# A change to a kernel

A Trainium2 kernel in raw Bass. Each change is traced through the code before it is run; then its result is given, and at the end why.

## The inputs

From the reference program:

~~~python
kernel_name = 'mk_gnn_resnorm_d2_gnn_r32_8f750e'
~~~

The reference program's inputs, by name, type and shape:

~~~text
x: float32 [3125, 64]
src: int32 [103125]
dst: int32 [103125]
L0_gnn_Wl: float32 [3, 64, 64]
L0_gnn_Wr: float32 [3, 64, 64]
L0_gnn_b: float32 [3, 64]
L1_gnn_Wi: float32 [128, 64]
L1_gnn_bi: float32 [128]
L1_gnn_Wq: float32 [4, 128, 128]
L1_gnn_bq: float32 [4, 128]
L1_gnn_Wk: float32 [4, 128, 128]
L1_gnn_bk: float32 [4, 128]
L1_gnn_Wv: float32 [4, 128, 128]
L1_gnn_bv: float32 [4, 128]
L1_gnn_Ws: float32 [4, 128, 128]
L1_gnn_bs: float32 [4, 128]
L1_gnn_Wbeta: float32 [4, 1, 384]
L1_gnn_ln_g: float32 [4, 128]
L1_gnn_ln_b: float32 [4, 128]
L1_gnn_W1: float32 [4, 512, 128]
L1_gnn_b1: float32 [4, 512]
L1_gnn_W2: float32 [4, 128, 512]
L1_gnn_b2: float32 [4, 128]
L1_gnn_Wo: float32 [64, 128]
L1_gnn_bo: float32 [64]
~~~

## The kernel

This version passes the check below. Parts that the changes do not touch are left out, as marked.

~~~python
from contextlib import ExitStack
import concourse.bass as bass
from concourse import mybir
ALU = mybir.AluOpType
ACT = mybir.ActivationFunctionType
AX = mybir.AxisListType
F32 = mybir.dt.float32
BF16 = mybir.dt.bfloat16
I32 = mybir.dt.int32
P = 128
DEBUG = False
def build(nc, t_in, out, dbg=None):
    N, D = t_in["x"].shape
    E = t_in["src"].shape[0]
    HID = t_in["wqkvs"].shape[1]
    LS, LT = t_in["wlr"].shape[0], t_in["wqkvs"].shape[0]
    FF = t_in["w1t"].shape[2]
    HEADS = 8
    DH = HID // HEADS
    VW = DH + 1
    KV = HID + HEADS * VW
    FC = FF // P
    T = -(-N // P)
    NP = T * P
    LAST = N - (T - 1) * P
    DUMMY = NP
    CH = 8
    CH_LOG = 3
    NB = 4
    GMAX = 2 * T + E // CH + NB
    EJ = -(-E // P)
    EL = E - (P - 1) * EJ
    JB = next(j for j in range(32, 0, -1) if EJ % (2 * j) == 0)
    DEG_CLAMP = 4095.0
    NEG = -1.0e30
    ZW = 512
    Z_STORES = 16 * (3 + -(-((E + CH) // ZW) // P))
    G = next(g for g in (5, 4, 3, 2, 1) if T % g == 0)
    LAG = G + 2
    SS = 64
    SC = SS // CH
    LO = 32
    HI = NP // LO
    PAIRS = -(-T // 2)
    Q = 32
    W_LOADS = 16 * (2 + LT + 2 + 1 + 6 + 2)
    ctx = ExitStack()
    with ctx:
        def sb(name, shape, dt=F32):
            return ctx.enter_context(nc.sbuf_tensor(name, shape, dt))
        def ps(name):
            return ctx.enter_context(nc.psum_tensor(name, [P, 512], F32))
        def sem(name):
            return ctx.enter_context(nc.semaphore(name))
        def dram(name, shape, dt=F32):
            return nc.dram_tensor(name, shape, dt, kind="Internal").ap()
        src_run = dram("src_run", (2 * E + CH + P,), I32)
        natural = dram("natural", (3, 64 * 64))
        posrec = dram("posrec", (NP, 4), I32)
        slot_ids = dram("slot_ids", (GMAX + NB, P, CH), I32)
        xtab = dram("xtab", (NP + 1, D))
        kvtab = dram("kvtab", (NP + 1, KV))
# ... lines 63 to 88 left out
        dnext = pool_b[:, 4 * EJ:5 * EJ].bitcast(I32)
        src_i = pool_b[:, 5 * EJ:6 * EJ].bitcast(I32)
        s_a, s_b, s_m, s_n = (pool_a[:, P * i:P * i + P] for i in range(4))
        s_at, s_bt = (pool_a[0:64, P * i:P * i + P] for i in (4, 5))
        s_next = pool_a[0:64, 6 * P:6 * P + 64]
        s_before = pool_a[:, 7 * P:8 * P]
        s_col = pool_a[:, 8 * P:8 * P + 8]
        s_place = pool_a[:, 8 * P + 8:8 * P + 9].bitcast(I32)
        s_src = pool_a[:, 8 * P + 9:8 * P + 10].bitcast(I32)
        disorder = sb("disorder", [P, 2])
        hot_hi = [pool_a[:, JB * 32 * u:JB * 32 * (u + 1)].bitcast(BF16).rearrange("p (j c) -> p j c", c=64) for u in range(2)]
        hot_lo = [pool_a[:, JB * 32 * (2 + u):JB * 32 * (3 + u)].bitcast(BF16).rearrange("p (j c) -> p j c", c=64) for u in range(2)]
        keys_bc = pool_a[:, 0:NP]
        greater = pool_a[:, NP:2 * NP]
        deg_nat = sb("deg_nat", [64, 64])
        off_nat = sb("off_nat", [64, 64])
        key_nat = sb("key_nat", [64, 64])
        rowsum = sb("rowsum", [64, 2])
        nat_row = pool_a[0:T, 2 * NP:2 * NP + 3 * P].rearrange("t (c p) -> t c p", c=3)
        nat_col = sb("nat_col", [P, 3, T])
        rank_f = sb("rank_f", [P, T])
        rank_i = sb("rank_i", [P, T], I32)
        rec = sb("rec", [P, T, 4], I32)
        run_at = sb("run_at", [P, 1])
        run_i = sb("run_i", [P, NB, 1], I32)
        raw = sb("raw", [P, NB, CH], I32)
        left = sb("left", [P, 1])
        valid = sb("valid", [P, CH])
        rawf = sb("rawf", [P, CH])
        ids_out = sb("ids_out", [P, NB, CH], I32)
        ids = sb("ids", [P, NB, CH], I32)
        xs = pool_a[:, 0:NB * CH * D].rearrange("p (u s d) -> p u s d", u=NB, s=CH)
        kv = pool_a[:, :].rearrange("p (u s d) -> p u s d", u=NB, s=CH)
        xp = pool_b[:, 0:T * D].rearrange("p (t d) -> p t d", d=D)
        kvn = pool_b[:, :].rearrange("p (t d) -> p t d", d=KV)
        x0 = sb("x0", [P, T, D])
        prod = sb("prod", [P, CH, HID])
        sage_work = prod[:, :, :].rearrange("p s d -> p (s d)")
        cat, catT = sage_work[:, 0:P], sage_work[:, P:2 * P]
        agg, part = (sage_work[:, 2 * P + i * D:2 * P + (i + 1) * D] for i in range(2))
        wlr, bl_bc = (sage_work[:, 2 * P + (2 + i * LS) * D:2 * P + (2 + (i + 1) * LS) * D].rearrange("p (l d) -> p l d", d=D)
                      for i in range(2))
        floors = sb("floors", [P, LS])
        wi = sb("wi", [D, HID])
        wqkvs = sb("wqkvs", [P, LT + 1, 4 * HID])
        w1 = sb("w1", [P, FF])
        w2 = sb("w2", [P, LT, FC, HID])
        bi_bc = sb("bi_bc", [P, HID])
        ones_row = sb("ones_row", [1, P])
        bqkvs_row = sb("bqkvs_row", [1, LT + 1, 4 * HID])
        b2_row = sb("b2_row", [1, LT, HID])
        wbeta_bc = sb("wbeta_bc", [P, LT, 3 * HID])
        lng_bc = sb("lng_bc", [P, LT, HID])
        lnb_bc = sb("lnb_bc", [P, LT, HID])
        b1_row = sb("b1_row", [LT * FC, P])
        b1_all = sb("b1_all", [P, LT * FC])
        b1 = sb("b1", [P, FC])
        arena = sb("arena", [P, 3, T, HID])
        h_all = arena[:, 0, :, :]
        q_all = arena[:, 1, :, :]
        r_all = arena[:, 2, :, :]
        y_all = arena[:, 0, :, 0:D]
        q_t = sb("q_t", [P, HID])
        empty = sb("empty", [P, CH])
        score = sb("score", [P, HEADS, CH + 1])
        top = sb("top", [P, HEADS])
        delta = sb("delta", [P, 2, HEADS, CH + 1])
        expo = sb("expo", [P, 2, HEADS, CH + 1])
        wv = sb("wv", [P, 2, CH + 1, HEADS * VW])
        acc = sb("acc", [P, G, HEADS * VW])
        rden = sb("rden", [P, G, HEADS])
        tri = sb("tri", [P, G, 3, HID])
        gate = sb("gate", [P, 4, G])
        y = sb("y", [P, G, HID])
        stats = sb("stats", [P, T, 6])
        mv = sb("mv", [P, T, 2])
        std = sb("std", [P, T])
        rstd = sb("rstd", [P, T])
        h1 = sb("h1", [P, G, HID])
        hs = sb("hs", [P, G, HID])
        turned_work = sb("turned_work", [P, 2 * G * P + 2 * FC * P])
        h1T = turned_work[:, 0:G * P]
        hT = turned_work[:, G * P:2 * G * P]
        gT = turned_work[:, 2 * G * P:].rearrange("p (u c k) -> p u c k", u=2, c=FC)
        triw = sb("triw", [P, G, 3 * HID])
        NC = G
        free_a = arena[:, :, :, :].rearrange("p a t d -> p (a t d)")
        def half(base, at, n):
            return base[:, at:at + n // 2].bitcast(BF16)
        cw = P * LO // 2
        in_a = 3 * T * HID // cw
        where = [(free_a, i * cw) for i in range(in_a)] + [(pool_a, 5 * LO * D // 2 + i * cw) for i in range(NC - in_a)]
        cnt = [half(space, at, P * LO)[0:HI, :].rearrange("a (d b) -> a d b", b=LO) for space, at in where[:NC]]
        xnat = pool_a[0:HI, 0:LO * D].rearrange("a (b f) -> a b f", b=LO)
        x3 = half(pool_a, LO * D, LO * 3 * D)[0:HI, :].rearrange("a (b c f) -> a b c f", b=LO, c=3)
        slot_f = pool_a[:, 0:T * SS].rearrange("p (t s) -> p t s", s=SS)
        slot_v = pool_a[:, T * SS:2 * T * SS].rearrange("p (t s) -> p t s", s=SS)
        raw64 = pool_a[:, 2 * T * SS:3 * T * SS].bitcast(I32).rearrange("p (t s) -> p t s", s=SS)
        slot_i = pool_a[:, 3 * T * SS:4 * T * SS].bitcast(I32).rearrange("p (t s) -> p t s", s=SS)
        a_at = 0
        halves = free_a[:, a_at:a_at + 2 * 2 * PAIRS * SS].rearrange("p (c t s) -> p c t s", c=2, s=SS)
        a_at += 2 * 2 * PAIRS * SS
# ... lines 191 to 198 left out
        SL = (T * SS + (NB - 1) * CH)
# ... lines 200 to 209 left out
        names = """const_pool const_dve dst_free dst_ld src_ld zero_st hot_ready hot_used hist_done
            pre_ready pre_done nat_ready nat_st nat_ld nat_ldb nat_turned rec_ready rec_st pos_ld deg_ready degT_done
            cnt_ready base_done meta_ready run_ready raw_in ids_ready ids_stored xgath
            x_ready x_st w_ld w_free catp catt catc mm_done y_free
            out_ready out_st past_wait ones_ready b1_done b1_used w1_ld kv_ready kv_st d_ready e_done z_ready z_done var_ready std_done h1_ready h1_turned h1T_ready f1_done g_done f2_done hs_ready hs_turned hT_ready proj_done x1_ready x1_turned xT_ready hi_done hi_ready gelu_done fvar_ready fstd_done h_saved w_ready sum_done acc_saved o_done
            raw64_ld lists_ready lists_st halves_ready halves_turned halvesT_ready halvesT_saved hot2_ready hot2_used
            next_ld src_i_ld disorder_ready disorder_done s_hot s_turned s_copied s_product s_placed s_stored
            cq_ready counts_st xnat_ld x3_ready big_done dbg_s""".split()
        S = {n: sem(n) for n in names}
        raw_ld = [sem(f"raw_ld{u}") for u in range(NB)]
        ids_st = [sem(f"ids_st{u}") for u in range(NB)]
        SG, TR = [([sem(f"{w}_ids_ld{u}") for u in range(NB)], [sem(f"{w}_rows_ld{u}") for u in range(NB)],
# ... lines 222 to 224 left out
        def base(eng, t):
            return eng.value_load(meta[0:1, bass.ds(t, 1)], min_val=0, max_val=GMAX)
        def disordered(eng):
            return eng.value_load(meta[0:1, 30:31], min_val=0, max_val=E)
        def chunk_total(eng):
            return eng.value_load(meta[0:1, T:T + 1], min_val=NB, max_val=GMAX)
        def wait_count(eng, semaphore, count):
            eng.wait_ge(semaphore, count)
            eng.sem_inc(S["past_wait"], 1)
        def whole_chunks(eng):
            return eng.value_load(meta[0:1, 31:32], min_val=NB, max_val=GMAX)
        def has_upper(eng, g, u, whole):
            middle = eng.value_load(ids[0:1, u, CH // 2:CH // 2 + 1], min_val=0, max_val=DUMMY)
            return (DUMMY - middle) * GMAX + whole > g
        def column(i):
            return p_f2[i % 2][:, i // 2 * P:(i // 2 + 1) * P]
        block = ctx.enter_context(nc.Block())
        @block.sync
        def _(sp):
# ... lines 244 to 261 left out
            sp.dma_start(xtab[N:NP + 1, :], zeros[0:NP + 1 - N, 0:D]).then_inc(S["zero_st"], 16)
            sp.dma_start(kvtab[DUMMY:DUMMY + 1, :], zeros[0:1, 0:KV]).then_inc(S["zero_st"], 16)
            sp.dma_start(wlr[:, :, :], t_in["wlr"].rearrange("l k n -> k l n")).then_inc(S["w_ld"], 16)
            sp.dma_start(wqkvs[:, 0:LT, :], t_in["wqkvs"].rearrange("l k n -> k l n")).then_inc(S["w_ld"], 16)
# ... lines 266 to 276 left out
            sp.dma_start(bi_bc[:, :], t_in["bi"].partition_broadcast(P)).then_inc(S["w_ld"], 16)
            sp.wait_ge(S["nat_ready"], 1)
            for i, t in enumerate((key_nat, off_nat, deg_nat)):
                sp.dma_start(natural[i, :].rearrange("(a b) -> a b", b=64), t[:, :]).then_inc(S["nat_st"], 16)
            sp.wait_ge(S["nat_st"], 48)
            sp.dma_start(keys_bc, natural[0:1, 0:NP].partition_broadcast(P)).then_inc(S["nat_ldb"], 16)
            for i in range(3):
                sp.dma_start(nat_row[:, i, :], natural[i, 0:NP].rearrange("(t p) -> t p", p=P)).then_inc(S["nat_ld"], 16)
            sp.wait_ge(S["rec_st"], 16 * T)
            sp.dma_start(posn[:, :, :], posrec.rearrange("(t p) c -> p t c", p=P)).then_inc(S["pos_ld"], 16)
            sp.wait_ge(S["meta_ready"], 1)
            total = chunk_total(sp)
            def feed(sems, layers, before=None, halves=False):
                ids_ld, rows_ld, chunk_done, gathered = sems
                sp.sem_inc(chunk_done, NB)
                whole = whole_chunks(sp)
                landed = [sp.alloc_register(f"landed{u}") for u in range(NB)] if halves else None
                for reg in landed or ():
                    sp.reg_mov(reg, 0)
                def pass_on(g, u, k):
                    if halves:
                        wait_count(sp, ids_ld[u], 16 * k)
                        sp.reg_add(landed[u], landed[u], 16 * (CH // 2))
                        with sp.If(has_upper(sp, g, u, whole)):
                            sp.reg_add(landed[u], landed[u], 16 * (CH // 2))
                        wait_count(sp, rows_ld[u], landed[u])
                    else:
                        wait_count(sp, rows_ld[u], 16 * CH * k)
                    sp.sem_inc(gathered, 1)
                with sp.Fori(0, layers) as layer:
                    if before:
                        before(layer)
                    with sp.Fori(0, total, NB) as g:
                        q = layer * total + g
                        k = q // NB
                        for u in range(NB):
                            wait_count(sp, chunk_done, q + (u + 1))
                            sp.dma_start(ids[:, u, :], slot_ids[bass.ds(g + u, 1), :, :].rearrange("a p s -> (a p) s")).then_inc(ids_ld[u], 16)
                            if u >= 2:
                                pass_on(g + (u - 2), u - 2, k + 1)
                            else:
                                with sp.If(g > 0):
                                    pass_on(g + (u - 2), u + NB - 2, k)
                    for u in range(NB - 2, NB):
                        pass_on(total + (u - NB), u, (layer + 1) * total // NB)
            def lists_by_chunk():
                with sp.Fori(0, total, NB) as g:
                    k = g // NB
                    for u in range(NB):
                        wait_count(sp, raw_ld[u], 16 * k + 16)
                        sp.sem_inc(S["raw_in"], 1)
                        wait_count(sp, S["ids_ready"], g + (u + 1))
                        sp.dma_start(slot_ids[bass.ds(g + u, 1), :, :].rearrange("a p s -> (a p) s"), ids_out[:, u, :]).then_inc(ids_st[u], 16)
                    for u in range(NB):
                        wait_count(sp, ids_st[u], 16 * k + 16)
                    sp.sem_inc(S["ids_stored"], NB)
            def lists_and_counts():
                sp.wait_ge(S["lists_ready"], 1)
                with sp.Fori(0, T) as t:
                    lo = base(sp, t)
                    with sp.Fori(lo, base(sp, t + 1)) as g:
                        at = (t * SS + (g - lo) * CH).with_bounds(min_val=0, max_val=SL - CH)
                        sp.dma_start(slot_ids[bass.ds(g, 1), :, :].rearrange("a p s -> (a p) s"), slot_list[:, bass.ds(at, CH)]).then_inc(S["lists_st"], 16)
                with sp.Fori(0, PAIRS) as k:
                    for v in range(4):
                        wait_count(sp, S["cq_ready"], 4 * k + (v + 3))
                        sp.dma_start(counts[bass.ds(2 * k, 2), :, v * Q * LO:(v + 1) * Q * LO].rearrange("c a f -> a c f"), cq[:, v % 2, :, :]).then_inc(cq_st[v % 2], 16)
                for v in range(2):
                    sp.wait_ge(cq_st[v], 16 * 2 * PAIRS)
                wait_count(sp, S["lists_st"], total * 16)
            def counts_in():
                with sp.Fori(0, LS) as layer:
                    with sp.If(layer > 0):
                        wait_count(sp, S["x_st"], layer * (16 * T))
                        wait_count(sp, S["mm_done"], layer * T)
                    sp.dma_start(xnat.rearrange("a b f -> a (b f)"), xtab[0:NP, :].rearrange("(a b) f -> a (b f)", b=LO)).then_inc(S["xnat_ld"], 16)
                    load_counts(layer)
            def load_counts(layer):
                with sp.Fori(0, T // G) as j:
                    for i in range(G):
                        n = layer * T + j * G + i
                        wait_count(sp, S["big_done"], n + 1)
                        sp.dma_start(cnt[i].rearrange("a d b -> a (d b)"), counts[bass.ds(j * G + i, 1), :, :].rearrange("c a f -> (c a) f")).then_inc(cnt_ld[i], 16)
# ... lines 360 to 366 left out
            def load_w1(layer):
                wait_count(sp, S["f1_done"], layer * T + (LAG + 1))
                sp.dma_start(w1[:, :], t_in["w1t"][bass.ds(layer, 1), :, :].rearrange("a k n -> (a k) n")).then_inc(S["w1_ld"], 16)
# ... lines 370 to 372 left out
        def _(pool):
# ... lines 374 to 390 left out
            def run_by_chunk():
                with pool.Fori(0, total, NB) as g:
                    for u in range(NB):
                        wait_count(pool, S["run_ready"], g + (u + 1))
                        pool.indirect_dma_start(raw[:, u, :], None, runs,
                                                bass.IndirectOffsetOnAxis(ap=run_i[:, u, :], axis=0)).then_inc(raw_ld[u], 16)
            def gather_all_slots(sems, layer, table, rows):
                ids_ld, rows_ld = sems[0:2]
                with pool.Fori(0, total, NB) as g:
                    k = (layer * total + g) // NB
                    for u in range(NB):
                        wait_count(pool, ids_ld[u], 16 * k + 16)
                        for s in range(CH):
                            pool.indirect_dma_start(rows[:, u, s, :], None, table,
                                                    bass.IndirectOffsetOnAxis(ap=ids[:, u, s:s + 1], axis=0)).then_inc(rows_ld[u], 16)
            landed = [pool.alloc_register(f"landed{u}") for u in range(NB)]
            for reg in landed:
                pool.reg_mov(reg, 0)
            def gather(sems, layer, table, rows):
                ids_ld, rows_ld = sems[0:2]
                whole = whole_chunks(pool)
                with pool.Fori(0, total, NB) as g:
                    k = (layer * total + g) // NB
                    for u in range(NB):
                        wait_count(pool, ids_ld[u], 16 * k + 16)
                        for s in range(CH // 2):
                            pool.indirect_dma_start(rows[:, u, s, :], None, table,
                                                    bass.IndirectOffsetOnAxis(ap=ids[:, u, s:s + 1], axis=0)).then_inc(rows_ld[u], 16)
                        pool.reg_add(landed[u], landed[u], 16 * (CH // 2))
                        with pool.If(has_upper(pool, g + u, u, whole)):
                            for s in range(CH // 2, CH):
                                pool.indirect_dma_start(rows[:, u, s, :], None, table,
                                                        bass.IndirectOffsetOnAxis(ap=ids[:, u, s:s + 1], axis=0)).then_inc(rows_ld[u], 16)
                            pool.reg_add(landed[u], landed[u], 16 * (CH - CH // 2))
            def all_read(sems, layer):
                for u in range(NB):
                    wait_count(pool, sems[1][u], 16 * CH * ((layer + 1) * total // NB))
            def store(table, rows, ready, stored, count):
                for t in range(T):
                    wait_count(pool, ready, count * T + (t + 1))
                    pool.indirect_dma_start(table, bass.IndirectOffsetOnAxis(ap=posn[:, t, 0:1], axis=0),
                                            rows[:, t, :], None).then_inc(stored, 16)
                wait_count(pool, stored, count * (16 * T) + 16 * T)
# ... lines 434 to 454 left out
            with pool.Fori(0, LT - 1) as layer:
                gather(TR, layer, kvtab, kv)
                for u in range(NB):
                    wait_count(pool, TR[1][u], landed[u])
                store(kvtab, kvn, S["kv_ready"], S["kv_st"], layer + 1)
            gather(TR, LT - 1, kvtab, kv)
            for t in range(T):
                pool.wait_ge(S["out_ready"], t + 1)
# ... lines 463 to 466 left out
        def _(dve):
# ... lines 468 to 475 left out
            dve.wait_ge(S["const_pool"], 4)
            nc.vector.tensor_scalar(ident[:, :], diff_i[:, :], 0.0, None, ALU.is_equal)
            nc.vector.tensor_scalar(upper[:, :], diff_i[:, :], 0.0, None, ALU.is_gt)
            nc.vector.tensor_copy(iota64[:, :], iota64_i[:, :])
# ... lines 480 to 506 left out
            nc.vector.tensor_copy(deg_nat[:, :], p_hist[0:64, 0:64])
            nc.vector.tensor_reduce(rowsum[:, 0:1], p_hist[0:64, 0:64], AX.X, ALU.add).then_inc(S["pre_ready"], 1)
            dve.drain()
            nc.vector.tensor_scalar(key_nat[:, :], deg_nat[:, :], DEG_CLAMP, 4096.0, ALU.min, ALU.mult)
# ... lines 511 to 516 left out
            dve.drain()
            nc.vector.tensor_tensor(off_nat[:, :], off_nat[:, :], deg_nat[:, :], ALU.subtract).then_inc(S["nat_ready"], 1)
            dve.wait_ge(S["nat_ldb"], 16)
            dve.wait_ge(S["nat_turned"], 3)
# ... lines 521 to 558 left out
            def mask_by_chunk():
                with dve.Fori(0, T) as t:
                    dve.drain()
                    nc.vector.tensor_copy(left[:, :], deg_pos[:, bass.ds(t, 1)])
                    with dve.Fori(base(dve, t), base(dve, t + 1)) as g:
# ... lines 564 to 572 left out
                        dve.drain()
                        nc.vector.tensor_scalar(ids_out[:, bass.ds(u, 1), :], rawf[:, :], float(DUMMY), None, ALU.add).then_inc(S["ids_ready"], 1)
            def sage_output(t, layer):
                wait_count(dve, S["mm_done"], layer * T + t + 1)
                nc.vector.tensor_tensor(part[:, :], p_y[:, 0:D], bl_bc[:, bass.ds(layer, 1), :], ALU.add)
                dve.drain()
                nc.vector.tensor_scalar(xp[:, bass.ds(t, 1), :], part[:, :], floors[:, bass.ds(layer, 1)], None, ALU.max)
                dve.drain().then_inc(S["x_ready"], 1)
            def sage_by_gather():
                with dve.Fori(0, LS) as layer:
                    with dve.Fori(0, T) as t:
                        dve.drain()
                        nc.vector.memset(agg[:, :], 0.0)
                        with dve.Fori(base(dve, t), base(dve, t + 1)) as g:
                            wait_count(dve, SG[3], layer * total + g + 1)
                            dve.drain()
                            nc.vector.tensor_reduce(part[:, :], xs[:, bass.ds(g % NB, 1), :, :].rearrange("p u s d -> p d (u s)"),
                                                    AX.X, ALU.add).then_inc(SG[2], 1)
                            dve.drain()
                            nc.vector.tensor_tensor(agg[:, :], agg[:, :], part[:, :], ALU.add)
                        dve.drain()
                        nc.vector.tensor_scalar(cat[:, 0:D], agg[:, :], inv_cnt[:, bass.ds(t, 1)], None, ALU.mult)
                        nc.vector.tensor_copy(cat[:, D:2 * D], xp[:, bass.ds(t, 1), :])
                        dve.drain().then_inc(S["catp"], 1)
                        sage_output(t, layer)
            def build_counts():
                dve.wait_ge(S["raw64_ld"], 16 * T)
                nc.vector.tensor_scalar(slot_f, raw64, 1.0, None, ALU.add)
                nc.vector.tensor_tensor(slot_v, iota64[:, 0:SS].unsqueeze(1).to_broadcast((P, T, SS)),
                                        deg_pos[:, :].unsqueeze(2).to_broadcast((P, T, SS)), ALU.is_lt)
                nc.vector.memset(slot_list[:, T * SS:SL], DUMMY)
                nc.vector.memset(halves[:, 0, T:2 * PAIRS, :], -1.0)
                nc.vector.memset(halves[:, 1, T:2 * PAIRS, :], -1.0)
                dve.drain()
                nc.vector.tensor_tensor(slot_f, slot_f, slot_v, ALU.mult)
                dve.drain()
                nc.vector.tensor_scalar(slot_v, slot_v, -float(DUMMY + 1), float(DUMMY), ALU.mult, ALU.add)
                nc.vector.tensor_scalar(slot_i, slot_f, -1.0, None, ALU.add)
                dve.drain()
# ... lines 612 to 621 left out
                with dve.Fori(0, PAIRS) as k:
                    for v in range(4):
                        wait_count(dve, S["hot2_used"], 4 * k + (v + 1))
                        for c, n in ((0, HI), (1, LO)):
                            ins = nc.vector.tensor_tensor(
                                hots[v % 2][c], iota64[:, 0:n].unsqueeze(1).to_broadcast((P, Q, n)),
                                halvesT[:, bass.ds(k, 1), c, v * Q:(v + 1) * Q].rearrange("p a d -> p (a d)").unsqueeze(2).to_broadcast((P, Q, n)),
                                ALU.is_equal)
                        ins.then_inc(S["hot2_ready"], 1)
            def sage_by_counts():
                with dve.Fori(0, LS) as layer:
                    wait_count(dve, S["xnat_ld"], 16 * layer + 16)
                    for c in range(3):
                        nc.vector.tensor_copy(x3[:, :, c, :], xnat)
                        dve.drain()
                        if c < 2:
                            nc.vector.tensor_tensor(xnat, xnat, x3[:, :, c, :], ALU.subtract)
                            dve.drain()
                    dve.drain().then_inc(S["x3_ready"], 1)
                    with dve.Fori(0, T // G) as j:
                        for i in range(G):
                            t = j * G + i
                            wait_count(dve, S["big_done"], layer * T + t + (NC + 1))
                            nc.vector.tensor_reduce(agg[:, :], p_big[i % 2][:, 0:3 * D].rearrange("p (c f) -> p f c", c=3), AX.X, ALU.add)
                            dve.drain()
                            nc.vector.tensor_scalar(cat[:, 0:D], agg[:, :], inv_cnt[:, bass.ds(t, 1)], None, ALU.mult)
                            nc.vector.tensor_copy(cat[:, D:2 * D], xp[:, bass.ds(t, 1), :])
                            dve.drain().then_inc(S["catp"], 1)
                            sage_output(t, layer)
            def place_edges():
                nc.vector.tensor_copy(s_next, off_nat[:, :])
                nc.vector.tensor_scalar(s_before, diff_i[:, :], 0.0, None, ALU.is_lt)
                nc.vector.tensor_scalar(s_col[:, 4:5], diff_i[:, 0:1], -1.0, float(2 * E + CH), ALU.mult, ALU.add)
                with dve.Fori(0, EJ) as j:
                    at = bass.ds(j, 1)
                    dve.drain()
                    nc.vector.tensor_scalar(s_a[:, 0:64], iota64[:, 0:64], dhi[:, at], None, ALU.is_equal)
                    nc.vector.tensor_scalar(s_b[:, 0:64], iota64[:, 0:64], dlo[:, at], None, ALU.is_equal)
                    nc.vector.tensor_copy(s_src, src_i[:, at])
                    nc.vector.tensor_scalar(s_col[:, 2:3], dhi[:, at], 0.0, None, ALU.is_ge)
                    nc.vector.tensor_scalar(s_col[:, 3:4], dhi[:, at], 0.0, s_col[:, 4:5], ALU.is_lt, ALU.mult)
                    dve.drain().then_inc(S["s_hot"], 1)
                    wait_count(dve, S["s_turned"], j + 1)
# ... lines 665 to 668 left out
                    nc.vector.tensor_copy(s_n, psum[4][:, 0:P])
                    nc.vector.tensor_tensor(s_b[:, 64:128], psum[2][:, 0:64], s_b[:, 0:64], ALU.mult)
                    dve.drain()
                    nc.vector.tensor_tensor(s_m, psum[3][:, 0:P], s_n, ALU.mult)
                    nc.vector.tensor_reduce(s_col[:, 0:1], s_b[:, 64:128], AX.X, ALU.add)
                    dve.drain()
                    nc.vector.tensor_tensor(s_m, s_m, s_before, ALU.mult)
                    dve.drain()
                    nc.vector.tensor_reduce(s_col[:, 1:2], s_m, AX.X, ALU.add)
                    dve.drain()
                    nc.vector.tensor_tensor(s_col[:, 0:1], s_col[:, 0:1], s_col[:, 1:2], ALU.add)
                    dve.drain()
                    nc.vector.tensor_tensor(s_col[:, 0:1], s_col[:, 0:1], s_col[:, 2:3], ALU.mult)
                    dve.drain()
                    nc.vector.tensor_tensor(s_place, s_col[:, 0:1], s_col[:, 3:4], ALU.add)
# ... lines 684 to 700 left out
            dve.drain()
            flat = x0[:, :, :].rearrange("p t d -> p (t d)")
            nc.vector.tensor_tensor(flat, flat, xp.rearrange("p t d -> p (t d)"), ALU.add)
            dve.drain()
            for t in range(T):
                nc.vector.bn_stats(stats[:, t, :], x0[:, t, :])
            dve.drain()
            for t in range(T):
                nc.vector.bn_aggr(mv[:, t, :], stats[:, t, :])
            dve.drain()
            nc.vector.tensor_scalar(std[:, :], mv[:, :, 1], 1e-5, None, ALU.add)
            dve.drain().then_inc(S["var_ready"], 1)
            dve.wait_ge(S["std_done"], 1)
            nc.vector.reciprocal(rstd[:, :], std[:, :])
            dve.drain()
            for t in range(T):
                nc.vector.tensor_scalar(x0[:, t, :], x0[:, t, :], mv[:, t, 0:1], rstd[:, t:t + 1], ALU.subtract, ALU.mult)
            dve.drain()
            nc.vector.memset(kvn[:, :, :], 1.0)
            nc.vector.memset(ones_row[:, :], 1.0)
            dve.drain().then_inc(S["ones_ready"], 1)
            dve.wait_ge(S["b1_done"], 1)
            nc.vector.tensor_copy(b1_all[:, :], p_t2[:, 0:LT * FC])
            dve.drain().then_inc(S["b1_used"], 1)
            with dve.Fori(0, T // G) as j:
                nc.vector.tensor_copy(y[:, :, 0:D], x0[:, bass.ds(j * G, G), :])
                dve.drain().then_inc(S["x1_ready"], 1)
                wait_count(dve, S["hi_done"], j * G + G)
                for i in range(G):
                    nc.vector.tensor_tensor(h1[:, i, :], column(i), bi_bc[:, :], ALU.add)
                dve.drain().then_inc(S["hi_ready"], 1)
                wait_count(dve, S["hs_ready"], j * G + G)
                nc.vector.tensor_copy(h_all[:, bass.ds(j * G, G), :], hs[:, :, :])
                dve.drain().then_inc(S["h_saved"], 1)
            def scores(g, ql, layer):
                u = g % NB
                wait_count(dve, TR[3], ql + 1)
                dve.drain()
                nc.vector.tensor_tensor(prod[:, :, :], kv[:, bass.ds(u, 1), :, 0:HID].rearrange("p u s d -> p (u s) d"),
                                        q_t[:, :].unsqueeze(1).to_broadcast((P, CH, HID)), ALU.mult)
                nc.vector.tensor_scalar(empty[:, :], ids[:, bass.ds(u, 1), :], float(DUMMY), NEG, ALU.is_equal, ALU.mult)
                dve.drain()
                nc.vector.tensor_reduce(score[:, :, 0:CH].rearrange("p h s -> p s h"),
                                        prod[:, :, :].rearrange("p s (h d) -> p s h d", d=DH), AX.X, ALU.add)
                dve.drain()
                nc.vector.tensor_tensor(score[:, :, 0:CH], score[:, :, 0:CH],
                                        empty[:, :].unsqueeze(1).to_broadcast((P, HEADS, CH)), ALU.add)
                dve.drain()
                nc.vector.tensor_reduce(top[:, :], score[:, :, :], AX.X, ALU.max)
                dve.drain()
                nc.vector.tensor_tensor(delta[:, bass.ds(g % 2, 1), :, :].rearrange("p a h s -> p (a h) s"), score[:, :, :],
                                        top[:, :].unsqueeze(2).to_broadcast((P, HEADS, CH + 1)), ALU.subtract).then_inc(S["d_ready"], 1)
                dve.drain()
                nc.vector.tensor_copy(score[:, :, CH], top[:, :])
            def weigh(g, ql, sums):
                u, v = g % NB, g % 2
                wait_count(dve, S["e_done"], ql + 1)
                nc.vector.tensor_tensor(wv[:, bass.ds(v, 1), 0:CH, :].rearrange("p a s (h w) -> p (a s) h w", w=VW),
                                        kv[:, bass.ds(u, 1), :, HID:KV].rearrange("p u s (h w) -> p (u s) h w", w=VW),
                                        expo[:, bass.ds(v, 1), :, 0:CH].rearrange("p a h s -> p (a s) h").unsqueeze(3).to_broadcast((P, CH, HEADS, VW)),
                                        ALU.mult).then_inc(TR[2], 1)
                wait_count(dve, S["sum_done"], sums + 2)
                nc.vector.tensor_tensor(wv[:, bass.ds(v, 1), CH, :].rearrange("p a (h w) -> p (a h) w", w=VW),
                                        p_acc[:, 0:HEADS * VW].rearrange("p (h w) -> p h w", w=VW),
                                        expo[:, bass.ds(v, 1), :, CH:CH + 1].rearrange("p a h s -> p (a h) s").to_broadcast((P, HEADS, VW)),
                                        ALU.mult).then_inc(S["w_ready"], 1)
            def slot(j, i, layer, m):
                t = j * G + i
                k = (i - LAG) % G
                dve.drain()
                nc.vector.tensor_copy(q_t[:, :], q_all[:, bass.ds(t, 1), :])
                nc.vector.memset(score[:, :, CH], 2 * NEG)
                first = base(dve, t)
                ql = layer * total + first
                scores(first, ql, layer)
                if i:
                    weigh(first + (2 * NB - 1), ql - 1, ql + layer * T + t - 2)
                else:
                    with dve.If(j > 0):
                        weigh(first + (2 * NB - 1), ql - 1, ql + layer * T + t - 2)
                if i == 1:
                    with dve.If(j > 0):
                        gate_logits(layer)
                with dve.Fori(first + 1, base(dve, t + 1)) as g:
                    ql = layer * total + g
                    scores(g, ql, layer)
                    weigh(g + (2 * NB - 1), ql - 1, ql + layer * T + t - 1)
                with dve.If(j > (LAG - 1 - i) // G):
                    new_state((t - LAG).with_bounds(min_val=0, max_val=T - 1), k, layer * T + t)
                if i == 0:
                    with dve.If(j > 0):
                        gated_parts((j - 1).with_bounds(min_val=0, max_val=T // G - 1), m * G)
                if i == 1:
                    with dve.If(j > 0):
                        gated(m)
                        normed(layer)
            def new_state(t, i, n):
                wait_count(dve, S["f2_done"], n + 1)
                nc.vector.tensor_tensor(hs[:, i, :], column(i), h1[:, i, :], ALU.add)
                dve.drain().then_inc(S["hs_ready"], 1)
                nc.vector.tensor_copy(h_all[:, bass.ds(t, 1), :], hs[:, i, :])
            def gated_parts(j, n):
                ts = bass.ds(j * G, G)
                wait_count(dve, S["acc_saved"], n + 1)
                accw = acc[:, :, :].rearrange("p i (h w) -> p i h w", w=VW)
                nc.vector.tensor_scalar(rden[:, :, :], accw[:, :, :, DH], 1e-16, None, ALU.add)
                nc.vector.tensor_copy(tri[:, :, 1, :], r_all[:, ts, :])
                dve.drain()
                nc.vector.reciprocal(rden[:, :, :], rden[:, :, :])
                dve.drain()
                for i in range(G):
                    nc.vector.tensor_tensor(tri[:, i, 0, :].rearrange("p (h w) -> p h w", w=DH), accw[:, i, :, 0:DH],
                                            rden[:, i, :].unsqueeze(2).to_broadcast((P, HEADS, DH)), ALU.mult)
                dve.drain()
                nc.vector.tensor_tensor(tri[:, :, 2, :], tri[:, :, 0, :], tri[:, :, 1, :], ALU.subtract)
                nc.vector.tensor_tensor(y[:, :, :], tri[:, :, 0, :], h_all[:, ts, :], ALU.add)
            def gate_logits(layer):
                dve.drain()
                nc.vector.tensor_tensor(triw[:, :, :], tri[:, :, :, :].rearrange("p i c f -> p i (c f)"),
                                        wbeta_bc[:, bass.ds(layer, 1), :].to_broadcast((P, G, 3 * HID)), ALU.mult)
                dve.drain()
                nc.vector.tensor_reduce(gate[:, 0, :], triw[:, :, :], AX.X, ALU.add)
                dve.drain().then_inc(S["z_ready"], 1)
            def gated(m):
                wait_count(dve, S["z_done"], m)
                nc.vector.tensor_scalar(gate[:, 2, :], gate[:, 1, :], -1.0, -1.0, ALU.mult, ALU.add)
                dve.drain()
                nc.vector.reciprocal(gate[:, 3, :], gate[:, 2, :])
                dve.drain()
                for i in range(G):
                    nc.vector.scalar_tensor_tensor(out=y[:, i, :], in0=tri[:, i, 2, :], scalar=gate[:, 3, i:i + 1], in1=y[:, i, :],
                                                   op0=ALU.mult, op1=ALU.add)
                dve.drain()
                for i in range(G):
# ... lines 835 to 842 left out
            def normed(layer):
                nc.vector.reciprocal(rstd[:, 0:G], std[:, 0:G])
                dve.drain()
                for i in range(G):
                    nc.vector.tensor_scalar(y[:, i, :], y[:, i, :], mv[:, i, 0:1], rstd[:, i:i + 1], ALU.subtract, ALU.mult)
                dve.drain()
                nc.vector.tensor_tensor(y[:, :, :], y[:, :, :], lng_bc[:, bass.ds(layer, 1), :].to_broadcast((P, G, HID)), ALU.mult)
                dve.drain()
                nc.vector.tensor_tensor(h1[:, :, :], y[:, :, :], lnb_bc[:, bass.ds(layer, 1), :].to_broadcast((P, G, HID)), ALU.add)
                dve.drain().then_inc(S["h1_ready"], 1)
            def new_states(n):
                wait_count(dve, S["f2_done"], n + G)
                for i in range(G):
                    nc.vector.tensor_tensor(hs[:, i, :], column(i), h1[:, i, :], ALU.add).then_inc(S["hs_ready"], 1)
                dve.drain()
                nc.vector.tensor_copy(h_all[:, T - G:T, :], hs[:, :, :])
# ... lines 859 to 874 left out
            dve.drain()
            nc.vector.tensor_scalar(y_all[:, :, :], q_all[:, :, 0:D], float(DH) ** 0.5, None, ALU.mult)
            dve.drain()
            nc.vector.tensor_tensor(y_all[:, :, :], y_all[:, :, :], x0[:, :, :], ALU.add)
# ... lines 879 to 890 left out
            for t in range(T):
                nc.vector.tensor_scalar(y_all[:, t, :], y_all[:, t, :], mv[:, t, 0:1], rstd[:, t:t + 1],
                                        ALU.subtract, ALU.mult).then_inc(S["out_ready"], 1)
        @block.scalar
        def _(act):
            act.wait_ge(S["meta_ready"], 1)
            def run_starts():
                act.sem_inc(S["ids_stored"], NB)
                with act.Fori(0, T) as t:
                    act.drain()
                    nc.scalar.activation(run_at[:, :], off_pos[:, bass.ds(t, 1)], ACT.Copy)
                    with act.Fori(base(act, t), base(act, t + 1)) as g:
                        wait_count(act, S["ids_stored"], g + 1)
                        act.drain()
                        nc.scalar.activation(run_i[:, bass.ds(g % NB, 1), :], run_at[:, :], ACT.Copy).then_inc(S["run_ready"], 1)
                        nc.scalar.activation(run_at[:, :], run_at[:, :], ACT.Copy, bias=float(CH))
            def counts_out():
                for k in range(PAIRS):
# ... lines 909 to 922 left out
            def turned_cats():
                with act.Fori(0, LS * T) as n:
                    wait_count(act, S["catt"], n + 1)
                    nc.scalar.copy(catT[:, :], p_t[:, 0:P]).then_inc(S["catc"], 1)
# ... lines 927 to 935 left out
            def turned(i, src, dst, name_in, name_out, n):
                wait_count(act, S[name_in], n + 1)
                nc.scalar.copy(dst[:, i * P:(i + 1) * P], src[:, 0:P]).then_inc(S[name_out], 1)
            def projections(t, n, bank):
                wait_count(act, S["proj_done"], n + 1)
                ts = bass.ds(t, 1)
                p = p_wide[bank]
                nc.scalar.activation(q_all[:, ts, :], p[:, 0:HID], ACT.Copy, scale=float(DH) ** -0.5)
                nc.scalar.activation(kvn[:, ts, 0:HID], p[:, HID:2 * HID], ACT.Copy)
                nc.scalar.activation(kvn[:, ts, HID:KV].rearrange("p a (h w) -> p (a h) w", w=VW)[:, :, 0:DH],
                                     p[:, 2 * HID:3 * HID].rearrange("p (h w) -> p h w", w=DH), ACT.Copy)
                nc.scalar.activation(r_all[:, ts, :], p[:, 3 * HID:4 * HID], ACT.Copy)
                act.drain().then_inc(S["kv_ready"], 1)
            def gelus(i, n, bank, behind=0):
                wait_count(act, S["f1_done"], n + 2)
                if behind:
                    wait_count(act, S["f2_done"], n - 1)
                for c in range(FC):
                    nc.scalar.activation(gT[:, i % 2, c, :], p_wide[bank][:, c * P:(c + 1) * P], ACT.Gelu, bias=b1[:, c:c + 1])
                act.drain().then_inc(S["g_done"], 1)
            def state_on(i, t, n):
                turned(i, p_turn[i % 2], hT, "hs_turned", "hT_ready", n)
                projections(t, n, i % 2)
            def weights_of(g, ql):
                wait_count(act, S["d_ready"], ql + 1)
                v = bass.ds(g % 2, 1)
                nc.scalar.activation(expo[:, v, :, :].rearrange("p a h s -> p (a h s)"),
                                     delta[:, v, :, :].rearrange("p a h s -> p (a h s)"), ACT.Exp)
                act.drain().then_inc(S["e_done"], 1)
            def save_sum(i, ql, n):
                wait_count(act, S["sum_done"], ql + n + 2)
                nc.scalar.copy(acc[:, i, :], p_acc[:, 0:HEADS * VW]).then_inc(S["acc_saved"], 1)
                act.drain().then_inc(S["sum_done"], 1)
            def gate_exp(m):
                wait_count(act, S["z_ready"], m)
                nc.scalar.activation(gate[:, 1, :], gate[:, 0, :], ACT.Exp, scale=-1.0)
                act.drain().then_inc(S["z_done"], 1)
            def deviations(m):
                wait_count(act, S["var_ready"], m + 1)
                nc.scalar.activation(std[:, 0:G], std[:, 0:G], ACT.Sqrt)
                act.drain().then_inc(S["std_done"], 1)
# ... lines 977 to 1042 left out
        def _(pe):
# ... lines 1044 to 1066 left out
            def product(layer, n):
                wait_count(pe, S["catp"], n + 1)
                nc.tensor.transpose(p_t[:, 0:P], cat[:, :], ident[:, :]).then_inc(S["catt"], 1)
                wait_count(pe, S["catc"], n + 1)
                nc.tensor.matmul(p_y[:, 0:D], catT[:, :], wlr[:, bass.ds(layer, 1), :], start=True, stop=True).then_inc(S["mm_done"], 1)
# ... lines 1072 to 1127 left out
            for name in ("h1_turned", "h1T_ready", "f1_done", "g_done", "f2_done"):
                pe.sem_inc(S[name], LAG)
            nc.tensor.matmul(p_acc[:, 0:HEADS * VW], ident[:, :], zeros[:, 0:HEADS * VW], start=True, stop=True).then_inc(S["sum_done"], 1)
            def turn(i, states, bank, name_in, count, name_out, rows=P):
                if count is not None:
                    wait_count(pe, S[name_in], count)
                nc.tensor.transpose(p_turn[bank][0:rows, 0:P], states[:, i, 0:rows], ident[:, :]).then_inc(S[name_out], 1)
            def project(i, layer, n, bank):
                wait_count(pe, S["hT_ready"], n + 1)
                nc.tensor.matmul(p_wide[bank][:, :], ones_row[:, :], bqkvs_row[:, bass.ds(layer, 1), :], start=True, stop=False)
                nc.tensor.matmul(p_wide[bank][:, :], hT[:, i * P:(i + 1) * P], wqkvs[:, bass.ds(layer, 1), :],
                                 start=False, stop=True).then_inc(S["proj_done"], 1)
            def project_all(layer, n):
                for i in range(G):
                    if i >= 2:
                        wait_count(pe, S["hT_ready"], n + (i - 1))
                    turn(i, hs, i % 2, "hs_ready", n + (i + 1), "hs_turned")
                    if i >= 3:
                        wait_count(pe, S["kv_ready"], n + (i - 2))
                    if i:
                        project(i - 1, layer, n + (i - 1), (i - 1) % 2)
                wait_count(pe, S["kv_ready"], n + (G - 2))
                project(G - 1, layer, n + (G - 1), (G - 1) % 2)
            def inner(i, n, bank):
                wait_count(pe, S["h1T_ready"], n + 1)
                for c in range(FC):
                    mm = nc.tensor.matmul(p_wide[bank][:, c * P:(c + 1) * P], w1[:, c * P:(c + 1) * P], h1T[:, i * P:(i + 1) * P],
                                          start=True, stop=True)
                mm.then_inc(S["f1_done"], 1)
            def outer(i, layer, n):
                wait_count(pe, S["g_done"], n + 1)
                nc.tensor.matmul(column(i), ones_row[:, :], b2_row[:, bass.ds(layer, 1), :], start=True, stop=False)
                for c in range(FC):
                    mm = nc.tensor.matmul(column(i), gT[:, i % 2, c, :], w2[:, bass.ds(layer, 1), c, :], start=False, stop=(c == FC - 1))
                mm.then_inc(S["f2_done"], 1)
            def add_chunk(g, ql):
                wait_count(pe, S["w_ready"], ql + 1)
                for s in range(CH + 1):
                    mm = nc.tensor.matmul(p_acc[:, 0:HEADS * VW], ident[:, :], wv[:, bass.ds(g % 2, 1), s, :],
                                          start=(s == 0), stop=(s == CH))
                mm.then_inc(S["sum_done"], 1)
# ... lines 1169 to 1227 left out
def kernel(**inputs):
# ... lines 1229 to 1249 left out
    for name, v in given.items():
        v = np.ascontiguousarray(v)
        arrays["in_" + name] = v
        t_in[name] = nc.dram_tensor("in_" + name, v.shape, mb.dt.from_np(v.dtype), kind="ExternalInput").ap()
    out = nc.dram_tensor("out_0", a["x"].shape, mb.dt.float32, kind="ExternalOutput").ap()
    dbg = nc.dram_tensor("dbg", (256, 128, 8), mb.dt.int32, kind="ExternalOutput").ap() if DEBUG else None
# ... lines 1256 to 1259 left out
~~~

## The check

Each version is built for the chip and then run in the instruction-level simulator with its race detector on. The run must end, and the outputs must be finite and agree with the reference within bounds. A version can fail by a data race, a semaphore race, a deadlock, NaN or inf, wrong values, a read of memory that it has not written, or a refusal by the build. The simulator fills memory that was never written with NaN and refuses most reads of bytes that still belong to an earlier tile.

## Change 1, to the kernel above

~~~diff
--- before.py
+++ after.py
@@ -122,8 +122,8 @@
         xp = pool_b[:, 0:T * D].rearrange("p (t d) -> p t d", d=D)
         kvn = pool_b[:, :].rearrange("p (t d) -> p t d", d=KV)
         x0 = sb("x0", [P, T, D])
-        prod = sb("prod", [P, CH, HID])
-        sage_work = prod[:, :, :].rearrange("p s d -> p (s d)")
+        prod = sb("prod", [P, CH, HEADS, VW])
+        sage_work = prod[:, :, :, :].rearrange("p s h w -> p (s h w)")
         cat, catT = sage_work[:, 0:P], sage_work[:, P:2 * P]
         agg, part = (sage_work[:, 2 * P + i * D:2 * P + (i + 1) * D] for i in range(2))
         wlr, bl_bc = (sage_work[:, 2 * P + (2 + i * LS) * D:2 * P + (2 + (i + 1) * LS) * D].rearrange("p (l d) -> p l d", d=D)
@@ -149,9 +149,7 @@
         r_all = arena[:, 2, :, :]
         y_all = arena[:, 0, :, 0:D]
         q_t = sb("q_t", [P, HID])
-        empty = sb("empty", [P, CH])
-        score = sb("score", [P, HEADS, CH + 1])
-        top = sb("top", [P, HEADS])
+        score = sb("score", [P, 2, HEADS, CH + 1])
         delta = sb("delta", [P, 2, HEADS, CH + 1])
         expo = sb("expo", [P, 2, HEADS, CH + 1])
         wv = sb("wv", [P, 2, CH + 1, HEADS * VW])
@@ -310,13 +308,13 @@
                         q = layer * total + g
                         k = q // NB
                         for u in range(NB):
-                            wait_count(sp, chunk_done, q + (u + 1))
-                            sp.dma_start(ids[:, u, :], slot_ids[bass.ds(g + u, 1), :, :].rearrange("a p s -> (a p) s")).then_inc(ids_ld[u], 16)
                             if u >= 2:
                                 pass_on(g + (u - 2), u - 2, k + 1)
                             else:
                                 with sp.If(g > 0):
                                     pass_on(g + (u - 2), u + NB - 2, k)
+                            wait_count(sp, chunk_done, q + (u + 1))
+                            sp.dma_start(ids[:, u, :], slot_ids[bass.ds(g + u, 1), :, :].rearrange("a p s -> (a p) s")).then_inc(ids_ld[u], 16)
                     for u in range(NB - 2, NB):
                         pass_on(total + (u - NB), u, (layer + 1) * total // NB)
             def lists_by_chunk():
@@ -734,24 +732,19 @@
                 dve.drain().then_inc(S["h_saved"], 1)
             def scores(g, ql, layer):
                 u = g % NB
+                this, other = bass.ds(g % 2, 1), bass.ds((g + 1) % 2, 1)
                 wait_count(dve, TR[3], ql + 1)
-                dve.drain()
-                nc.vector.tensor_tensor(prod[:, :, :], kv[:, bass.ds(u, 1), :, 0:HID].rearrange("p u s d -> p (u s) d"),
-                                        q_t[:, :].unsqueeze(1).to_broadcast((P, CH, HID)), ALU.mult)
-                nc.vector.tensor_scalar(empty[:, :], ids[:, bass.ds(u, 1), :], float(DUMMY), NEG, ALU.is_equal, ALU.mult)
-                dve.drain()
-                nc.vector.tensor_reduce(score[:, :, 0:CH].rearrange("p h s -> p s h"),
-                                        prod[:, :, :].rearrange("p s (h d) -> p s h d", d=DH), AX.X, ALU.add)
-                dve.drain()
-                nc.vector.tensor_tensor(score[:, :, 0:CH], score[:, :, 0:CH],
-                                        empty[:, :].unsqueeze(1).to_broadcast((P, HEADS, CH)), ALU.add)
-                dve.drain()
-                nc.vector.tensor_reduce(top[:, :], score[:, :, :], AX.X, ALU.max)
-                dve.drain()
-                nc.vector.tensor_tensor(delta[:, bass.ds(g % 2, 1), :, :].rearrange("p a h s -> p (a h) s"), score[:, :, :],
-                                        top[:, :].unsqueeze(2).to_broadcast((P, HEADS, CH + 1)), ALU.subtract).then_inc(S["d_ready"], 1)
-                dve.drain()
-                nc.vector.tensor_copy(score[:, :, CH], top[:, :])
+                nc.vector.tensor_tensor(prod[:, :, :, 0:DH], kv[:, bass.ds(u, 1), :, 0:HID].rearrange("p u s (h d) -> p (u s) h d", d=DH),
+                                        q_t[:, :].rearrange("p (h d) -> p h d", d=DH).unsqueeze(1).to_broadcast((P, CH, HEADS, DH)), ALU.mult)
+                nc.vector.tensor_scalar(prod[:, :, :, DH], ids[:, bass.ds(u, 1), :].rearrange("p u s -> p (u s)").unsqueeze(2).to_broadcast((P, CH, HEADS)),
+                                        float(DUMMY), NEG, ALU.is_equal, ALU.mult)
+                dve.drain()
+                nc.vector.tensor_reduce(score[:, this, :, 0:CH].rearrange("p a h s -> p s (a h)"), prod[:, :, :, :], AX.X, ALU.add)
+                dve.drain()
+                nc.vector.tensor_reduce(score[:, other, :, CH], score[:, this, :, :], AX.X, ALU.max)
+                dve.drain()
+                nc.vector.tensor_tensor(delta[:, this, :, :].rearrange("p a h s -> p (a h) s"), score[:, this, :, :].rearrange("p a h s -> p (a h) s"),
+                                        score[:, other, :, CH:CH + 1].rearrange("p a h s -> p (a h) s").to_broadcast((P, HEADS, CH + 1)), ALU.subtract).then_inc(S["d_ready"], 1)
             def weigh(g, ql, sums):
                 u, v = g % NB, g % 2
                 wait_count(dve, S["e_done"], ql + 1)
@@ -767,9 +760,9 @@
             def slot(j, i, layer, m):
                 t = j * G + i
                 k = (i - LAG) % G
-                dve.drain()
                 nc.vector.tensor_copy(q_t[:, :], q_all[:, bass.ds(t, 1), :])
-                nc.vector.memset(score[:, :, CH], 2 * NEG)
+                nc.vector.memset(score[:, :, :, CH], 2 * NEG)
+                dve.drain()
                 first = base(dve, t)
                 ql = layer * total + first
                 scores(first, ql, layer)
~~~

### Trace

1. Hunks in order.
 - Buffers: `prod` goes from [P, CH, HID] to [P, CH, HEADS, VW]; `sage_work` is rebuilt as its flat view.
 - `empty` and `top` go; `score` gains an axis of two.
 - `feed` on the sync queue: `pass_on` moves ahead of the `chunk_done` wait and the `ids` load.
 - `scores`: the leading drain goes, the mask is written into `prod[:, :, :, DH]`, one reduction replaces reduce plus add, the maximum goes to `score[:, other, :, CH]`, and the last drain and copy go.
 - `slot`: the drain moves behind the `q_t` copy and the memset, which now covers both halves.

2. Shapes. CH is 8, HEADS is 8, VW = DH + 1. The flat `prod` grows by CH * HEADS = 64 floats, so every `sage_work` offset that fitted before still fits. `sage_work` slices are flat columns, and the new view is contiguous. Net SBUF growth is 256 B for `prod` plus 288 B for `score`, less 64 B, which is 480 B per partition. That is small, and the total cannot be formed.

3. Is the multiply legal? Output `prod[:, :, :, 0:DH]` is (P, 8, 8, DH) with steps 8*VW, VW, 1. The `kv` input has steps KV, DH, 1; the one-wide `u` axis folds into `s`. `q_t` has steps 0, DH, 1. That is three free dimensions each, the rank that `weigh` uses with `expo` steps 1, CH + 1, 0. All operands are fp32 in SBUF and start at partition 0. Legal.

4. Who writes `prod[:, :, :, DH]` before the reduction reads it? The `tensor_scalar` on `ids[:, bass.ds(u, 1), :]`, broadcast to (P, CH, HEADS). It covers all 64 cells and writes -1e30 for a dummy slot, a zero otherwise. DUMMY is far below 2^24, so the fp32 comparison is exact. A `dve.drain()` follows before `tensor_reduce(..., prod[:, :, :, :], AX.X, ALU.add)`. The sum is dot product plus mask, as the removed add gave. No unwritten column remains.

5. The reduction's output `"p a h s -> p s (a h)"`: `a` has one entry and step 72, `h` has step 9 over 8 entries, so the merge holds. Output (P, 8, 8) matches the reduced input. The maximum has input (P, 1, 8, 9) and output (P, 1, 8). The subtraction has (P, 8, 9) from both operands after `to_broadcast`. Shapes agree.

6. Running maximum by hand for a tile whose `first` is 6 with three chunks. The memset puts -2e30 in both CH columns.
 - g = 6: this = 0, other = 1. Scores go to half 0, the maximum over nine entries goes to half 1's CH, and delta[CH] = -2e30 - m0, whose exponential is 0.
 - g = 7: this = 1, other = 0. Half 1's CH holds m0; the new maximum m1 goes to half 0's CH; delta[CH] = m0 - m1.
 - g = 8: this = 0, its CH holds m1; m2 goes to half 1's CH.
 With `first` odd the halves swap, and both are initialised. The next tile resets both. For a one-chunk tile the other half's column is written and then reset. The recurrence equals the old `score[:, :, CH] = top`.

7. Does anything need the removed leading drain? The first operation of `scores(g)` writes `prod`. Its last reader is the reduction in `scores(g-1)`, followed by two drains there. `q_t` and the memset are followed by the moved drain in `slot`. The score columns are touched only after the drain behind the `prod` writes, so the previous subtraction's reads and the previous maximum's write are drained first. Inside the loop the hazards are closed.

8. Does anything need the drain that stood behind the subtraction? `weigh` comes next and touches `wv`, `kv`, `expo` and `p_acc`, none of which `scores` writes. `delta` for chunk g replaces chunk g-2's, and `weigh` for g-2 has already waited for `e_done`, so ScalarE has read it. The next `d_ready` comes after fresh drains, so `expo` read by `weigh` is finished before ScalarE overwrites it.

9. Slot boundary: can the memset of the CH columns pass the preceding subtraction, which reads them? At j = 0 `new_state` is not entered (`j > (LAG - 1 - i) // G` fails), so no drain may lie between. This is a write after a read on one engine. The maximum's own write is drained before the subtraction, so there is no write-after-write. The Trainium skill says the VectorE queue is strict FIFO, and in its VectorE page that a next operation starts only once the last input is consumed and the pipe is emptying; its stale-data warning concerns read-after-write. That warning is honoured here, since every value read back has a drain behind its write. Also, the `q_t` copy lies between the subtraction and the memset. This access is the weakest but ordered in direction.

10. The `q_t` copy ahead of the drain: its last reader is the multiply in the previous `scores`, drained several times since. It reads `q_all`, which ScalarE writes; no preceding undrained DVE write to `q_all` is printed. The last DVE copy before layer 0 and the one at the end of `new_states` touch `hs` and `h_all` only. Lines behind `new_states` are left out and are not guessed at.

11. Can the new `feed` order deadlock? First trip, g = 0:
 - u = 0 and u = 1 skip `pass_on`; `chunk_done` starts at NB = 4, so loads 0 and 1 go.
 - u = 2: `pass_on(0, 0, 1)` waits for `ids_ld[0]` ≥ 16 and its rows. Load 0 was issued, so the gather runs. Then load 2.
 - u = 3: `pass_on` of chunk 1, load 3.
 Middle trip, g = 4, u = 0: `pass_on(2, 2, 1)`, with load 2 issued; then the wait for `chunk_done` ≥ 5, meaning chunk 0 weighed. `weigh` of 0 follows `scores` of 1, needing `gathered` ≥ 2; three have been passed. It proceeds.
 End: chunks total-2 and total-1 are passed by the trailing loop, both loaded. No cycle.

12. Does `has_upper` read the right `ids`? At g = 4, u = 0 it reads slot 2, holding chunk 2; slot 2 is reloaded only at u = 2, behind `chunk_done` ≥ 7. The wait value k = 1 matches one load. Counts on `rows_ld[u]` keep one chunk in flight per semaphore: chunk g + 4 is gathered only after its ids load, issued after chunk g passed. So no wait can be met by a later chunk's increments.

13. DVE reads `ids` in `scores(g)`, drains, and `weigh(g)` increments `TR[2]` later; the overwriting load waits for it. That order stands. Printed lines outside the diff name neither `empty[` nor `top[`.

14. Weighing: values, shapes and queue counts all close. The riskiest new access is `nc.vector.memset(score[:, :, :, CH], 2 * NEG)` ahead of the drain, closed by in-order issue on one engine after the subtraction `tensor_tensor(delta...)` has taken its inputs. A strict detector treating it as unordered is the residual risk, together with left-out lines. The forecast is that the version passes.

Verdict before the run: it passes the check (chance of passing: 83 in 100).

### Result

The version failed with a data race.

~~~text
RaceCondition: Single-core race (core 0)
WRITE(score) without proper synchronization with prior op READ(score) which is DVE instruction #801, but this WRITE is only synchronized with DVE instructions through #800.
Prior Instruction I-3767 : DVE TensorTensor out=[dt.float32@delta_set:R[DVE_tmp_3768][[144, 128], [1, 72]]] in=[dt.float32@score_set:R[DVE_tmp_3750][[144, 128], [1, 72]], dt.float32@score_set:R[DVE_tmp_3764][[144, 128], [9, 8], [0, 9]]] op=AluOpType.subtract  update:S[d_ready]++1
Current Instruction I-3899 : DVE Memset out=[dt.float32@score_set+8:[[144, 128], [9, 16]]] mode=Const constant=4056543946 
~~~

## Trying a fix

The message sets the Memset of `score` from offset 8, 16 elements at step 9, against `delta`'s subtraction, DVE #801, whose `in` list names `score_set` twice; the write is synchronized only through #800. `scores` now ends with that subtraction, since the change removed the drain and copy behind it. At a slot boundary with no other drain between, `weigh`, the `q_t` copy and then the memset follow. Queue order alone did not settle this write after a read, as step 9 assumed. The line at fault is the memset, left ahead of `slot`'s moved drain. Here a drain is to lie between subtraction and memset, while the `q_t` copy stays ahead of a drain for the multiply. Swapping memset and drain gives both. No other printed place repeats the slip.

~~~diff
--- before.py
+++ after.py
@@ -762,6 +762,6 @@
                 k = (i - LAG) % G
                 nc.vector.tensor_copy(q_t[:, :], q_all[:, bass.ds(t, 1), :])
+                dve.drain()
                 nc.vector.memset(score[:, :, :, CH], 2 * NEG)
-                dve.drain()
                 first = base(dve, t)
                 ql = layer * total + first
~~~

The drain now finishes the last subtraction before either CH column is reset, and still finishes the `q_t` copy before the multiply. The memset is in turn finished by the drain behind the `prod` writes, well ahead of the maximum that reads the columns. No count, buffer or space total moves. What remains is a second race that the first hid, in left-out lines or on the reordered `feed`; the printed order argues against one. Chance of passing: 88 in 100.

The patched version passed the check.

The run confirms that exchanging the memset and the drain in `slot` removes the race, and that no second fault shows under this check; the patched version was not run on a chip. The patch cures the fault: the number of drains stays as the change left it. The drain in front of the multiply still finishes the `q_t` copy, and the drain behind the two `prod` writes in `scores` finishes the memset before the maximum reads its columns. It gives up only the memset's place ahead of the drain. The `feed` hunk was not tested alone.

## Why change 1 failed

The rule comes from the message: for this detector a write after a read on the one DVE queue needs a drain between them, or a wait that covers the read. The waits in the `weigh` that follows the last `scores` of a slot do not, since that `weigh` serves the chunk before. Before the change, the `dve.drain()` that opened `slot` gave that order, and so did the drain behind the subtraction in `scores`.

Whether a chip would be harmed is unclear. The Trainium skill's TensorE and PSUM pages call the VectorE queue strict FIFO. Its VectorE page puts the next op after the last input is consumed, but also says that an op that is not held starts earlier. Its measured stale cases are read-after-write only.

The trace in hindsight. Step 9 found the exact pair and the drainless path at j = 0, then closed it with strict FIFO and "Also, the `q_t` copy lies between the subtraction and the memset". Issue order was taken for completion order, and an intervening instruction for a synchronization. The VectorE page's remark that a next op not held starts earlier was passed over. The printed code showed the convention: the original `slot` opened with `dve.drain()` before writing `q_t` and `score`, and `scores` drained between the subtraction's read of `score` and the copy into `score[:, :, CH]`, itself a write after a read.

Step 14 repeated the closure and counted the detector's strictness as residual risk, although the check runs with the race detector on. Step 7's statement that the score columns are touched only after the drain behind the `prod` writes holds inside `scores`, but it does not cover the memset in `slot`. Step 8 asked whether anything needs the drain that stood behind the subtraction and looked mainly at `weigh`; the memset in the next `slot` needed it once the drain at the head of `slot` had moved. Step 10's claim about `q_t` holds: its reader, the multiply, has drains behind it in `scores`, which is why the copy could stay ahead of the drain in the patched version. That version passes with the rest of the change unaltered.

To carry over. When a change removes or moves a drain on VectorE, list for each later write the last undrained read or write of the same bytes, and for each later read the last undrained write, along every path, through inner loops and with conditionals taken and skipped. This race detector wants a drain, or a wait that covers the earlier access, there even for a write after a read on the same engine.
